# A change to a kernel

A Trainium2 kernel in raw Bass. Each change is traced through the code before it is run; then its result is given, and at the end why.

## The inputs

From the reference program:

~~~python
kernel_name = 'mk_gnn_resnorm_d2_gnn_r32_d3fb3a'
~~~

The reference program's inputs, by name, type and shape:

~~~text
x: float32 [3125, 128]
src: int32 [103125]
dst: int32 [103125]
edge_attr_64: float32 [103125, 64]
edge_weight: float32 [103125]
L1_gnn_W_node: float32 [128, 128]
L1_gnn_W_edge: float32 [128, 64]
L1_gnn_a: float32 [4, 96]
~~~

## The kernel

This version passes the check below. Parts that the changes do not touch are left out, as marked.

~~~python
from contextlib import ExitStack
import numpy as np
import concourse.bass as bass
from concourse import mybir
F32, BF16, F16, I32, I16 = (mybir.dt.float32, mybir.dt.bfloat16, mybir.dt.float16, mybir.dt.int32, mybir.dt.int16)
ALU, ACT = mybir.AluOpType, mybir.ActivationFunctionType
AX = mybir.AxisListType
P = 128
N, D, E, DE = 3125, 128, 103125, 64
H, HD = 4, 32
NB = -(-N // P)
NL = N - (NB - 1) * P
NP = NB * P
RS = 112
SH = 31
HE = SH * P
NH = -(-E // HE)
NG = NH // 2
SG = 2 * SH
NT = NH * SH
LP, LU = divmod(E - (NH - 1) * HE, SH)
RW = -(-E // P)
RF, RL = divmod(E, RW)
LAYERS = 3
GW = D + 2 * H
MW = D + H + 1
TBL = NP + 2 * P
EPS = 1e-5
BANK = 512
BPB = BANK // P
U = 64
HP = U // 2
W1, WR = 375, 275
assert W1 * WR == E and RF == P - 1 and RL >= U
HIP = NB + 1
REC = 6
NCH = -(-NB // 4)
PC = 5
NPC = NB // PC
RING = 6
UNITS = [(k, u, min(2, SH - u)) for k in range(2) for u in range(0, SH, 2)]
CHUNKS = [UNITS[i:i + BPB] for i in range(0, len(UNITS), BPB)]
NC = len(CHUNKS)
NE = NG * NC
EPRE = 3 * NC
EPB = 4
ER = 4
DR = 5
RR = 3
LB = 4
SETS = U // 4
UP = float(2 ** 14)
FAR = -float(2 ** 127)
GONE = 3.0e38
TPG = 5
SPH = -(-SH // TPG)
TG = -(-SH // 4)
CUT = (0, 12, 24, 25)
assert NE - EPRE == EPB * 20 and NPC * PC == NB
def build(nc, x, src, dst, edge_attr, edge_weight, w_node, w_edge, att, out):
    ctx = ExitStack()
    def dram(name, shape, dt):
        return nc.dram_tensor(name, shape, dt, kind="Internal").ap()
    rec_d = dram("rec_d", (P * RW + U, REC), BF16)
    adj = dram("adj", (NB, P, HIP * P), F32)
    lh_d = dram("lh_d", (NB, P, 2 * U * 2), BF16)
# ... lines 67 to 70 left out
    with ctx:
        def sb(name, shape, dt, c=ctx):
            return c.enter_context(nc.sbuf_tensor(name, shape, dt))
        ident, ones = sb("ident", [P, P], F32), sb("ones", [P, P], F32)
        iota_lo, iota_hi = sb("iota_lo", [P, P], BF16), sb("iota_hi", [P, HIP], BF16)
        Jb, J16 = sb("Jb", [P, U], BF16), sb("J16", [P, U], F16)
# ... lines 77 to 92 left out
        with ExitStack() as early:
# ... lines 94 to 106 left out
                nrow, rowf = sb("nrow", [P, NB], F32, c), sb("rowf", [P, NB], F32, c)
                cnt, offf = sb("cnt", [P, NB], F32, c), sb("offf", [P, NB], F32, c)
                rowi = sb("rowi", [P, NB], I32, c)
                drow = sb("drow", [P, DR, W1], I32, c)
            with ExitStack() as c:
                L = [sb(f"L{i}", [P, HP, P], BF16, c) for i in range(LB)]
                Hw = [sb(f"Hw{i}", [P, 3, HP, 2, HIP], BF16, c) for i in range(2)]
                Hh = sb("Hh", [P, 2, HP, HIP], BF16, c)
                recs = sb("recs", [P, RR, U, REC], BF16, c)
                Z = sb("Z", [P, 2, 5, P], BF16, c)
                dup = sb("dup", [P, 3, 5, U, 2], BF16, c)
                rows = [sb(f"rows{i}", [P, 8, BPB, P], F32, c) for i in range(2)]
        with ExitStack() as c:
            pieces = sb("pieces", [P, RING, PC, BANK], F32, c)
            yT, x1T = sb("yT", [P, 2, BANK], F32, c), sb("x1T", [P, 2, BANK], F32, c)
            xb = sb("xb", [P, NB, D], F32, c)
            src_t = sb("src_t", [P, NT], I32, c)
# ... lines 124 to 141 left out
            g_m, g_e = sb("g_m", [P, NB, H], F32, c), sb("g_e", [P, NB, H], F32, c)
            g_num = sb("g_num", [P, NB, MW], F32, c)
        mid.close()
        with ExitStack() as c:
            Att = [sb(f"Att{i}", [P, H * NB, P], F32, c) for i in range(2)]
            Lq = [sb(f"Lq{i}", [P, HP, P], F16, c) for i in range(2)]
            Hq = sb("Hq", [P, 2, HP, HIP], F16, c)
            Hx = [sb(f"Hx{i}", [P, 2, HP, H, HIP], F16, c) for i in range(2)]
            lhd = sb("lhd", [P, 3, 2, U, 2], BF16, c)
            zr = sb("zr", [P, 3, U, H], F32, c)
            am = sb("am", [P, 2, H, U], F32, c)
            am2, ex = sb("am2", [P, 2, H, U], F32, c), sb("ex", [P, 2, H, U], F32, c)
            Z16 = sb("Z16", [P, 2, 2, H, P], F16, c)
            wdup = sb("wdup", [P, 2, 2 * H, U, 2], F16, c)
            mx, sm = sb("mx", [P, 2, H], F32, c), sb("sm", [P, 3, H], F32, c)
            fm, fe = sb("fm", [P, 2, 2, H], F32, c), sb("fe", [P, 2, 2, H], F32, c)
            miss = sb("miss", [P, NB], F32, c)
            scale = sb("scale", [P, NB, H], F32, c)
            oT, on = sb("oT", [P, P], F32, c), sb("on", [P, D], F32, c)
        bank = [ctx.enter_context(nc.psum_tensor(f"bank{i}", [P, BANK], F32)) for i in range(8)]
# ... lines 162 to 171 left out
        s = {n: ctx.enter_context(nc.semaphore(n)) for n in names}
# ... lines 173 to 175 left out
        ANY_LAYERS = [("spmm", g_x[l], g_x[l + 1], 2) for l in range(LAYERS)]
        ANY_ATT = [("max", g_h, g_max, 3), ("sum", g_h, g_sum, 3)]
        passes = ANY_LAYERS + ANY_ATT
        def edge_tiles(eng, tiles, edges, signal):
            full = NH - 1
            split = lambda a: a.rearrange("p (h u) -> p h u", u=SH)
            eng.dma_start(split(tiles)[:, 0:full, :],
                          edges[0:full * HE].rearrange("(h p u) -> p h u", p=P, u=SH)).then_inc(signal, 16)
            last = edges[full * HE:E]
            eng.dma_start(tiles[0:LP, full * SH:NT], last[0:LP * SH].rearrange("(p u) -> p u", u=SH)).then_inc(signal, 16)
            eng.dma_start(tiles[LP:LP + 1, full * SH:full * SH + LU],
                          last[LP * SH:LP * SH + LU].rearrange("(o u) -> o u", o=1)).then_inc(signal, 16)
        def blocks_of(c):
            return range(4 * c, min(NB, 4 * c + 4))
        block = ctx.enter_context(nc.Block())
        @block.sync
        def _(sp):
            sp.wait_ge(s["clears"], 4)
            firsts = dst[0:E].rearrange("(r w) -> r w", w=W1)[:, 0:1]
            for k in range(3):
                r0, r1 = k * P, min(WR, (k + 1) * P)
                sp.dma_start(fcol[0:r1 - r0, k:k + 1], firsts[r0:r1, :], allow_slow_non_contiguous=True).then_inc(s["ld_f"], 16)
            def load_rows(a, t, n):
                sp.dma_start(a[0:RS, 0:RW], e_rows(t)[0:RS, :]).then_inc(s[n], 16)
                sp.dma_start(a[RS:RF, 0:RW], e_rows(t)[RS:RF, :]).then_inc(s[n], 16)
                sp.dma_start(a[RF:RF + 1, 0:RL], e_rest(t)).then_inc(s[n], 16)
# ... lines 202 to 207 left out
            for h in range(H):
                sp.dma_start(acat[h * HD:(h + 1) * HD, :, h], att[h, :].rearrange("(k d) -> d k", k=3),
                             allow_slow_non_contiguous=True).then_inc(s["ld_wt"], 16)
            sp.dma_start(wn[:, :], w_node).then_inc(s["ld_wt"], 16)
            for k in range(2):
                sp.dma_start(we2[:, k, :], w_edge).then_inc(s["ld_wt"], 16)
            def load_attr(g):
                buf, last = g % 2, g == NG - 1
                view = edge_attr[g * (SG * P):g * (SG * P) + (HE if last else SG * P), :]\
                    .rearrange("(k p u) d -> k p (u d)", p=P, u=SH)
                for k in range(1 if last else 2):
                    sp.dma_start(ea[:, buf, k, :, :].rearrange("p u d -> p (u d)"), view[k]).then_inc(s[f"ea{buf}"], 16)
                if last:
                    rest = edge_attr[(NH - 1) * HE:E, :]
                    sp.dma_start(ea[0:LP, buf, 1, :, :].rearrange("p u d -> p (u d)"),
                                 rest[0:LP * SH, :].rearrange("(p u) d -> p (u d)", u=SH)).then_inc(s[f"ea{buf}"], 16)
                    sp.dma_start(ea[LP:LP + 1, buf, 1, 0:LU, :].rearrange("p u d -> p (u d)"),
                                 rest[LP * SH:LP * SH + LU, :].rearrange("(o u) d -> o (u d)", o=1)).then_inc(s[f"ea{buf}"], 16)
# ... lines 226 to 235 left out
                .then_inc(s["rec_out"], 16)
            for g in range(2, EPRE // NC + 2):
                sp.wait_ge(s["eaT_ps"], (g - 1) * NC)
                load_attr(g)
            def store_dup(j):
                sp.wait_ge(s["dup_sb"], j + 1)
                sp.dma_start(lh_d[j, :, :], dup[:, j % 3, 0:2, :, :].rearrange("p q u k -> p (q u k)")).then_inc(s[f"dup{j % 3}"], 16)
            def adjacency():
                store_dup(0)
                store_dup(1)
                for j in range(NB):
                    if j + 2 < NB:
                        store_dup(j + 2)
                    g = (j + 9) // 2
                    if j % 2 == 1 and EPRE // NC + 2 <= g < NG:
                        sp.wait_ge(s["eaT_ps"], (g - 1) * NC)
                        load_attr(g)
                    sp.wait_ge(s["oct_sb"], 8 * (j + 1))
                    for c in range(2):
                        for d in range(2):
                            r0 = c * U + d * HIP
                            d0 = d * U + c * HP
                            sp.dma_start(adj[j, d0:d0 + HP, :].rearrange("d (i n) -> i d n", n=P),
                                         rows[j % 2][r0:r0 + HIP, :, :, :].rearrange("i o v n -> i (o v) n")).then_inc(s[f"adj{j % 2}"], 16)
            def load_piece(n):
                c, q = n // NPC % NCH, n % NPC
                if n >= RING:
                    sp.wait_ge(s["pc_used"], n - RING + 1)
                w = len(blocks_of(c)) * P
                sp.dma_start(pieces[:, n % RING, :, 0:w], adj[q * PC:(q + 1) * PC, :, c * BANK:c * BANK + w].rearrange("j p n -> p j n"))\
                    .then_inc(s[f"pc{n % RING}"], 16)
            def load_half(h):
                b = h % 4
                if h >= 4:
                    sp.wait_ge(s["p4_ps"], (h - 3) * SPH)
                sp.dma_start(lob[:, b, :], slp[0, h * SH:(h + 1) * SH, :].rearrange("(o t) e -> o (t e)", o=1)
                             .broadcast_to([P, HE])).then_inc(s[f"bc{b}"], 16)
                for v in range(4):
                    n = len(range(v, SH, 4))
                    sp.dma_start(hib[32 * v:32 * v + 32, b, 0:n, :], slp[1, h * SH + v:h * SH + v + 4 * n - 3:4, :]
                                 .rearrange("(o t) e -> o t e", o=1).broadcast_to([32, n, P])).then_inc(s[f"bh{b}"], 16)
            def layers():
                sp.wait_ge(s["elog_sb"], NG)
                sp.wait_ge(s["adj0"], 64 * (NB - NB // 2))
                sp.wait_ge(s["adj1"], 64 * (NB // 2))
                for k in range(3):
                    sp.wait_ge(s[f"dup{k}"], 16 * len(range(k, NB, 3)))
                for n in range(RING):
                    load_piece(n)
# ... lines 285 to 300 left out
            def store_half(h):
                sp.wait_ge(s["z_ready"], h + 1)
                a = elog[:, h * SH:(h + 1) * SH, :]
                n = P if h < NH - 1 else LP
                sp.dma_start(z_d[h * HE:h * HE + n * SH, :].rearrange("(p u) f -> p (u f)", u=SH),
                             a[0:n, :, :].rearrange("p u f -> p (u f)")).then_inc(s["z_out"], 16)
                if h == NH - 1:
                    sp.dma_start(z_d[E - LU:E, :].rearrange("(o u) f -> o (u f)", o=1),
                                 a[LP:LP + 1, 0:LU, :].rearrange("p u f -> p (u f)")).then_inc(s["z_out"], 16)
            def scores():
                sp.wait_ge(s["z_pad"], 1)
                sp.dma_start(z_d[E:E + U, :].rearrange("(o u) f -> o (u f)", o=1),
                             sel[0:1, 0:2, :, :].rearrange("p k u h -> p (k u h)")[:, 0:U * 2].rearrange("p (o n) -> p o n", o=1)
                             .broadcast_to([1, 2, U * 2])).then_inc(s["pad_out"], 16)
                for h in range(NH):
                    if h + 3 < NH:
                        load_half(h + 3)
                    store_half(h)
            def attention():
                for j in range(NB):
                    if j >= 3:
                        sp.wait_ge(s["hx_ready"], 2 * (j - 2))
                    else:
                        sp.wait_ge(s["z_out"], 16 * (NH + 1))
                    sp.dma_start(lhd[:, j % 3, :, :, :].rearrange("p q u k -> p (q u k)"), lh_d[j, :, :]).then_inc(s[f"lhd{j % 3}"], 16)
                for k in range(3):
                    b0, b1 = CUT[k], CUT[k + 1]
# ... lines 328 to 333 left out
            def any_path():
# ... lines 335 to 343 left out
                for t in g_x + [g_h, g_max, g_sum]:
                    w = t.shape[1]
                    sp.dma_start(t.rearrange("(p r) w -> p r w", p=P), g_zero[:, 0:w].rearrange("p (o w) -> p o w", o=1)
                                 .broadcast_to([P, TBL // P, w])).then_inc(s["g_zeroed"], 16)
                sp.wait_ge(s["g_zeroed"], 16 * (LAYERS + 4))
                sp.wait_ge(s["ld_x"], 48)
# ... lines 350 to 373 left out
        def _(pool):
# ... lines 375 to 393 left out
            pool.iota(iota_lo[:, :], pattern=[[1, P]], base=0, channel_multiplier=0,
                      allow_small_or_imprecise_dtypes=True).then_inc(c, 1)
            pool.iota(iota_hi[:, :], pattern=[[1, HIP]], base=0, channel_multiplier=0,
                      allow_small_or_imprecise_dtypes=True).then_inc(c, 1)
            turned = Jb[:, :].rearrange("p (o c v) -> p o c v", c=2, v=BPB)
            steps = [[-BPB, 8], [-HP, 2], [-1, BPB]]
# ... lines 400 to 407 left out
            pool.wait_ge(c, 14)
            pool.tensor_copy(J16[:, :], Jb[:, :]).then_inc(c, 1)
            for base, sign in ((0, 1), (31, -1)):
                pool.wait_ge(s["lane_set"], 1 + (sign < 0))
# ... lines 412 to 420 left out
            def adjacency():
                pool.wait_ge(s["off_ready"], 1)
                pool.wait_ge(s["rec_out"], 32)
                for j in range(NB):
                    if j >= RR:
                        pool.wait_ge(s["z_dve"], j - RR + 1)
                        pool.wait_ge(s["z_act"], j - RR + 1)
                    pool.indirect_dma_start(out=recs[:, j % RR, :, :].rearrange("p u f -> p (u f)"), out_offset=None, in_=rec_d,
                                            in_offset=bass.IndirectOffsetOnAxis(ap=off[:, j:j + 1], axis=0))\
                        .then_inc(s[f"recs{j % RR}"], 16)
            def attention():
                pool.wait_ge(s["z_out"], 16 * (NH + 1))
                for j in range(NB):
                    if j >= 3:
                        pool.wait_ge(s["s1_sb"], j - 2)
                    pool.indirect_dma_start(out=zr[:, j % 3, :, :].rearrange("p u f -> p (u f)"), out_offset=None, in_=z_d,
                                            in_offset=bass.IndirectOffsetOnAxis(ap=off[:, j:j + 1], axis=0))\
                        .then_inc(s[f"zr{j % 3}"], 16)
            def any_tiles(k):
                kind, table, result, gathers = passes[k]
                n0 = k * NT
                with pool.Fori(0, NT) as t:
                    pool.wait_ge(s["g_keys"], t + (n0 + 1))
                    pool.sem_inc(s["g_armed"], 1)
                    def gather(rows, t_, col, w):
                        pool.indirect_dma_start(out=rows[:, 0:w], out_offset=None, in_=t_,
                                                in_offset=bass.IndirectOffsetOnAxis(ap=g_ki[:, col:col + 1], axis=0))\
                            .then_inc(s[f"g_in{k}"], 16)
# ... lines 449 to 456 left out
                    pool.indirect_dma_start(out=result, out_offset=bass.IndirectOffsetOnAxis(ap=g_so[:, 0:1], axis=0),
                                            in_=g_new[:, 0:result.shape[1]], in_offset=None).then_inc(s["g_out"], 16)
                    pool.wait_ge(s["g_out"], t * 16 + (n0 + 1) * 16)
                    pool.sem_inc(s["g_done"], 1)
            def any_path():
# ... lines 462 to 470 left out
                pool.iota(g_trash[:, :], pattern=[[0, 1]], base=NP + P, channel_multiplier=1,
                          allow_small_or_imprecise_dtypes=True).then_inc(g, 1)
                pool.wait_ge(g, 6)
                pool.affine_select(out=g_low[:, :], in_=g_low[:, :], compare_op=ALU.is_ge, fill=0.0, base=-1,
# ... lines 475 to 490 left out
        def _(pe):
# ... lines 492 to 495 left out
            pe.matmul(bank[2][:, 0:H], we2[:, :, :].rearrange("p k d -> p (k d)"), acat[:, 2, :],
                      start=True, stop=True).then_inc(s["wt_ps"], 1)
            pe.wait_ge(s["diag_ready"], 1)
            pe.matmul(bank[3][:, 0:3 * P], ones[:, :], diag[:, :, :].rearrange("p k n -> p (k n)"), start=True, stop=True)\
                .then_inc(s["fb_ps"], 1)
            pe.wait_ge(s["bad_sb"], 1)
            pe.matmul(bank[4][:, 0:1], ones[:, :], bad[:, 2:3], start=True, stop=True).then_inc(s["bad_ps"], 1)
            pe.wait_ge(s["wt_sb"], 1)
            def logits(q):
                if q < NE:
                    g, ci = divmod(q, NC)
                    if ci == 0:
                        pe.wait_ge(s[f"ea{g % 2}"], (g // 2 + 1) * 32 + (16 if g == NG - 1 else 0))
                    if q >= 2:
                        pe.wait_ge(s["eaT_sb"], q - 1)
# ... lines 511 to 526 left out
            def turn_records(j):
                pe.wait_ge(s["z_dve"], j + 1)
                pe.wait_ge(s["z_act"], j + 1)
                if j >= 1:
                    pe.wait_ge(s["dup_sb"], j)
                else:
                    pe.wait_ge(s["wt_sb"], 1)
                for q in range(5):
                    m = pe.matmul(bank[2][:, q * U:(q + 1) * U], Z[:, j % 2, q, :], Jb[:, :], start=True, stop=True)
                m.then_inc(s["j_ps"], 1)
            def octet(n, o):
                m = 4 * n + o
                if o == 0:
                    pe.wait_ge(s["lh_ready"], n + 1)
                if m >= 2:
                    pe.wait_ge(s["oct_sb"], m - 1)
                for i in range(8):
                    c, v = i % 2, i // 2
                    pp = o * 8 + c * BPB + v
                    for k in range(3):
                        mm = pe.matmul(bank[m % 2][c * U:c * U + 2 * HIP, v * P:(v + 1) * P],
                                       Hw[n % 2][:, k, pp, :, :].rearrange("p d i -> p (d i)"), L[n % LB][:, pp, :],
                                       start=(k == 0), stop=(k == 2), tile_position=(0, c * U))
                mm.then_inc(s["oct_ps"], 1)
            def adjacency():
                turn_records(0)
                turn_records(1)
                q = EPRE
                for j in range(NB):
                    for hf in range(2):
                        n = 2 * j + hf
                        octet(n, 0)
                        if q < NE + 2:
                            logits(q)
                            q += 1
                        octet(n, 1)
                        if q < NE + 2:
                            logits(q)
                            q += 1
                        octet(n, 2)
                        octet(n, 3)
                        if hf == 0 and j + 2 < NB:
                            turn_records(j + 2)
            def chunk_turned(l, c):
                n = l * NCH + c
                pe.wait_ge(s["yT_sb"], n + 1)
                if 2 <= n < 2 * NCH + 2:
                    pe.wait_ge(s["xb_sb"], n - 1)
                elif n >= 2:
                    pe.wait_ge(s["y3_sb"], n - 2 * NCH - 1)
                for k, b in enumerate(blocks_of(c)):
                    m = pe.transpose(bank[2 + n % 2][:, k * P:(k + 1) * P], yT[:, n % 2, k * P:(k + 1) * P], ident[:, :])
                m.then_inc(s["yt_ps"], 1)
            def x1_turned(c):
                pe.wait_ge(s["x1_ready"], c + 1)
                if c >= 1:
                    pe.wait_ge(s["x1T_sb"], c)
                for k, b in enumerate(blocks_of(c)):
                    m = pe.transpose(bank[4][:, k * P:(k + 1) * P], xs[:, b, :], ident[:, :])
                m.then_inc(s["x1T_ps"], 1)
            def node_products(c):
                pe.wait_ge(s["x1T_sb"], c + 1)
                if c >= 1:
                    pe.wait_ge(s["h_sb"], c)
                for k, b in enumerate(blocks_of(c)):
                    m = pe.matmul(bank[5 + k // 2][:, k % 2 * GW:(k % 2 + 1) * GW], x1T[:, c % 2, k * P:(k + 1) * P], wext[:, :],
                                  start=True, stop=True)
                m.then_inc(s["h_ps"], 1)
# ... lines 595 to 628 left out
            def turn_sources():
                pe.wait_ge(s["lohi_sb"], 1)
                for k in range(2):
                    for q in range(7):
                        n = k * 7 + q
                        r = min(P, NT - q * P)
                        if n >= 4:
                            pe.wait_ge(s["slt_sb"], n - 3)
                        pe.transpose(bank[4 + n % 4][0:r, 0:P], lohi_f[:, k, q * P:q * P + r], ident[:, :]).then_inc(s["lohi_ps"], 1)
# ... lines 638 to 655 left out
            def turn_weights(j):
                pe.wait_ge(s["zhi_sb"], j + 1)
                pe.wait_ge(s["zlo_sb"], j + 1)
                if j >= 1:
                    pe.wait_ge(s["wdup_sb"], j)
                if j >= 3:
                    pe.wait_ge(s["fin_sb"], j - 2)
                for q in range(2 * H):
                    m = pe.matmul(bank[6][:, q * U:(q + 1) * U], Z16[:, j % 2, q // H, q % H, :], J16[:, :], start=True, stop=True)
                m.then_inc(s["q_ps"], 1)
            def weights_set(j, q):
                n, i = 2 * j + q // 8, 16 * j + q
                if q % 8 == 0:
                    pe.wait_ge(s["hx_ready"], n + 1)
                if i >= 3:
                    pe.wait_ge(s["set_sb"], i - 2)
                for v in range(4):
                    pp = q % 8 * 4 + v
                    for k in range(2):
                        for d in range(2):
                            rows = slice(d * U, (d + 1) * U)
                            m = pe.matmul(bank[i % 3 * 2 + d][:, v * H * NB:(v + 1) * H * NB].rearrange("p (h i) -> p h i", h=H),
                                          Lq[n % 2][rows, pp, :], Hx[n % 2][rows, k, pp, :, 0:NB], start=(k == 0), stop=(k == 1))
                m.then_inc(s["set_ps"], 1)
            def product(j, lo, hi):
                if lo == 0:
                    pe.wait_ge(s["set_sb"], 16 * (j + 1))
                    if j >= 1:
                        pe.wait_ge(s["oT_sb"], j)
                for i in range(lo, hi):
                    for h in range(H):
                        m = pe.matmul(bank[7][h * HD:(h + 1) * HD, 0:P], xa[:, i, h * HD:(h + 1) * HD], Att[j % 2][:, h * NB + i, :],
                                      start=(i == 0), stop=(i == NB - 1), tile_position=(0, h * HD))
                if hi == NB:
                    m.then_inc(s["pr_ps"], 1)
            def turn_result(j):
                pe.wait_ge(s["oT_sb"], j + 1)
                pe.wait_ge(s["wdup_sb"], min(NB, j + 3))
                if j >= 1:
                    pe.wait_ge(s["fin_sb"], j)
                pe.transpose(bank[6][:, 0:P], oT[:, :], ident[:, :]).then_inc(s["t_ps"], 1)
            def attention():
                pe.wait_ge(s["p4_sb"], NH * SPH)
                turn_weights(0)
                for j in range(NB + 2):
                    for q in range(SETS):
                        if j < NB:
                            weights_set(j, q)
                        if 1 <= j <= NB:
                            product(j - 1, q * NB // SETS, (q + 1) * NB // SETS)
                        if q == 2 and j >= 2:
                            turn_result(j - 2)
                        if q == 8 and j + 1 < NB:
                            turn_weights(j + 1)
            def any_tiles(k):
                kind = passes[k][0]
                w = {"spmm": D, "max": H * P, "sum": MW}[kind]
                n0 = k * NT
                with pe.Fori(0, NT) as t:
                    pe.wait_ge(s["g_keys"], t + (n0 + 1))
                    pe.matmul(bank[0][:, 0:P], ones[:, :], g_diag[:, 0, :], start=True, stop=True).then_inc(s["g_bc"], 1)
                    pe.wait_ge(s["g_msgs"], t + (n0 + 1))
                    if kind == "max":
# ... lines 719 to 722 left out
            def any_path():
# ... lines 724 to 728 left out
                for b in range(NB):
# ... lines 730 to 733 left out
                    if b:
                        pe.wait_ge(s["g_hs"], b)
                    pe.matmul(bank[3][:, 0:GW], g_x1T[:, :], wext[:, :], start=True, stop=True).then_inc(s["g_h"], 1)
                for k in range(LAYERS, len(passes)):
                    any_tiles(k)
# ... lines 739 to 748 left out
        def _(act):
# ... lines 750 to 758 left out
            act.wait_ge(s["ld_w"], 48)
            act.copy(rec[:, :, 2], w_r[:, :]).then_inc(s["wp1"], 1)
            act.wait_ge(s["fb_ps"], 1)
            act.copy(fbs[:, :], bank[3][:, 0:WR]).then_inc(s["fb_sb"], 1)
            act.wait_ge(s["wr1"], 1)
            act.copy(rec[:, :, 3], wt[:, 0, :]).then_inc(s["wp2"], 1)
            act.wait_ge(s["wr2"], 1)
            act.copy(rec[:, :, 4], wt[:, 1, :]).then_inc(s["wp3"], 1)
            def logits(q):
                if q < NE:
# ... lines 769 to 784 left out
            def split_records(j):
                act.wait_ge(s[f"recs{j % RR}"], 16 * (j // RR + 1))
                act.wait_ge(s["clean"], 1)
                if j >= 2:
                    act.wait_ge(s["j_ps"], j - 1)
                for d in range(2):
                    rows = slice(d * U, (d + 1) * U)
                    m = act.copy(Z[rows, j % 2, 0:2, d * U:(d + 1) * U], recs[rows, j % RR, :, 0:2].rearrange("p u f -> p f u"))
                m.then_inc(s["z_act"], 1)
            def duplicate(j):
                act.wait_ge(s["j_ps"], j + 1)
                if j >= 3:
                    act.wait_ge(s["lh_ready"], 2 * (j - 2))
                    act.wait_ge(s[f"dup{j % 3}"], 16 * (j // 3))
                act.copy(dup[:, j % 3, :, :, :].rearrange("p q u k -> p (q u) k"),
                         bank[2][:, 0:5 * U].rearrange("p (n o) -> p n o", o=1).broadcast_to([P, 5 * U, 2])).then_inc(s["dup_sb"], 1)
            def octet(n, o):
                j, hf = divmod(n, 2)
                m = 4 * n + o
                if hf == 0 and o == 0 and j >= 2:
                    act.wait_ge(s[f"adj{j % 2}"], 64 * (j // 2))
                act.wait_ge(s["oct_ps"], m + 1)
                act.copy(rows[j % 2][0:U + 2 * HIP, hf * 4 + o, :, :].rearrange("p v n -> p (v n)"), bank[m % 2][0:U + 2 * HIP, :])\
                    .then_inc(s["oct_sb"], 1)
            def adjacency():
                split_records(0)
                split_records(1)
                duplicate(0)
                duplicate(1)
                q = EPRE
                for j in range(NB):
                    if j + 2 < NB:
                        split_records(j + 2)
                    for hf in range(2):
                        n = 2 * j + hf
                        octet(n, 0)
                        if q < NE + 2:
                            logits(q)
                            q += 1
                        octet(n, 1)
                        if q < NE + 2:
                            logits(q)
                            q += 1
                        octet(n, 2)
                        octet(n, 3)
                        if hf == 0 and j + 2 < NB:
                            duplicate(j + 2)
            def chunk_evacuated(n):
                w = len(blocks_of(n % NCH)) * P
                act.wait_ge(s["pc_used"], (n + 1) * NPC)
                if n == 0:
                    act.wait_ge(s["adj0"], 64 * (NB - NB // 2))
                    act.wait_ge(s["adj1"], 64 * (NB // 2))
                if n >= 2:
                    act.wait_ge(s["yt_ps"], n - 1)
                act.copy(yT[:, n % 2, 0:w], bank[n % 2][:, 0:w]).then_inc(s["yT_sb"], 1)
            def sources_turned():
                for n in range(14):
                    k, q = divmod(n, 7)
                    r = min(P, NT - q * P)
                    act.wait_ge(s["lohi_ps"], n + 1)
                    act.copy(slt[0:r, k, q, :], bank[4 + n % 4][0:r, 0:P]).then_inc(s["slt_sb"], 1)
            def squares_of(c):
                act.wait_ge(s["less_ready"], c + 1)
                for b in blocks_of(c):
                    m = act.activation(junk[:, :], xs[:, b, :], ACT.Square, bias=st[:, 0, b:b + 1], accum_out=st[:, 1, b:b + 1])
                    act.drain()
                act.sem_inc(s["squares"], 1)
                bs = blocks_of(c)
                act.wait_ge(s["var_ready"], c + 1)
                act.activation(st[:, 2, bs[0]:bs[-1] + 1], st[:, 1, bs[0]:bs[-1] + 1], ACT.Sqrt).then_inc(s["std_ready"], 1)
            def x1_turned(c):
                w = len(blocks_of(c)) * P
                act.wait_ge(s["x1T_ps"], c + 1)
                if c >= 2:
                    act.wait_ge(s["h_ps"], c - 1)
                act.copy(x1T[:, c % 2, 0:w], bank[4][:, 0:w]).then_inc(s["x1T_sb"], 1)
            def nodes_out(c):
                act.wait_ge(s["h_ps"], c + 1)
                if c >= 2:
                    act.wait_ge(s["part_ready"], c - 1)
                bs = blocks_of(c)
                for k in range(0, len(bs), 2):
                    n = min(2, len(bs) - k)
                    hp = bank[5 + k // 2][:, 0:n * GW].rearrange("p (b n) -> p b n", b=n)
                    act.copy(xa[:, bs[k]:bs[k] + n, :], hp[:, :, 0:D])
                    m = act.copy(sc8[:, c % 2, k:k + n, :], hp[:, :, D:GW])
                m.then_inc(s["h_sb"], 1)
# ... lines 873 to 889 left out
            def exps(j):
                act.wait_ge(s["s1_sb"], j + 1)
                if j >= 2:
                    act.wait_ge(s["q_ps"], j - 1)
                    act.wait_ge(s["zlo_sb"], j - 1)
                    act.wait_ge(s["scale_sb"], j - 1)
                act.activation(ex[:, j % 2, :, :], am2[:, j % 2, :, :], ACT.Exp)
                act.activation(fe[:, j % 2, :, :], fm[:, j % 2, :, :], ACT.Exp).then_inc(s["e_sb"], 1)
                act.drain()
                for d in range(2):
                    rows = slice(d * U, (d + 1) * U)
                    m = act.activation(Z16[rows, j % 2, 0, :, d * U:(d + 1) * U], ex[rows, j % 2, :, :], ACT.Copy, scale=UP)
                m.then_inc(s["zhi_sb"], 1)
            def duplicate_weights(j):
                act.wait_ge(s["q_ps"], j + 1)
                if j >= 2:
                    act.wait_ge(s["hx_ready"], 2 * (j - 1))
                act.copy(wdup[:, j % 2, :, :, :].rearrange("p q u k -> p (q u) k"),
                         bank[6][:, :].rearrange("p (n o) -> p n o", o=1).broadcast_to([P, BANK, 2])).then_inc(s["wdup_sb"], 1)
            def weights_set(j, q):
                i = 16 * j + q
                if q == 0 and j >= 2:
                    act.wait_ge(s["pr_ps"], j - 1)
                act.wait_ge(s["set_ps"], i + 1)
                p0 = q % 2 * HP + q // 2 * BPB
                o = Att[j % 2][:, :, :].rearrange("p i (d q) -> p d i q", d=2)[:, :, :, p0:p0 + BPB]
                for d in range(2):
                    m = act.copy(o[:, d, :, :], bank[i % 3 * 2 + d][:, 0:4 * H * NB].rearrange("p (q i) -> p i q", q=4))
                m.then_inc(s["set_sb"], 1)
            def result_evacuated(j):
                act.wait_ge(s["pr_ps"], j + 1)
                if j >= 1:
                    act.wait_ge(s["t_ps"], j)
                act.copy(oT[:, :], bank[7][:, 0:P]).then_inc(s["oT_sb"], 1)
            def last_norm(k):
                act.wait_ge(s["less_ready"], NCH + k + 1)
                for b in range(CUT[k], CUT[k + 1]):
                    act.activation(junk[:, :], xs[:, b, :], ACT.Square, bias=st[:, 0, b:b + 1], accum_out=st[:, 1, b:b + 1])
                    act.drain()
                act.sem_inc(s["squares"], 1)
                act.wait_ge(s["var_ready"], NCH + k + 1)
                act.activation(st[:, 2, CUT[k]:CUT[k + 1]], st[:, 1, CUT[k]:CUT[k + 1]], ACT.Sqrt).then_inc(s["std_ready"], 1)
            def attention():
                act.wait_ge(s["z_out"], 16 * (NH + 1))
                act.wait_ge(s["clean"], 2)
                exps(0)
                exps(1)
                duplicate_weights(0)
                for j in range(NB + 2):
                    for q in range(SETS):
                        if j < NB:
                            weights_set(j, q)
                        if q == 0 and j >= 2:
                            result_evacuated(j - 2)
                        if q == 3 and j + 2 < NB:
                            exps(j + 2)
                        if q == 9 and j + 1 < NB:
                            duplicate_weights(j + 1)
                    for k in range(3):
                        if j == CUT[k + 1] + 1:
                            last_norm(k)
            def any_path():
# ... lines 952 to 955 left out
                for b in range(NB):
                    act.wait_ge(s["g_T"], b + 1)
                    if b:
                        act.wait_ge(s["g_h"], b)
                    act.copy(g_x1T[:, :], bank[2][:, 0:P]).then_inc(s["g_Ts"], 1)
                    act.wait_ge(s["g_h"], b + 1)
                    act.copy(hx[:, b, :], bank[3][:, 0:GW]).then_inc(s["g_hs"], 1)
                with act.Fori(0, NT) as t:
                    act.wait_ge(s["g_arg"], t + 1)
# ... lines 965 to 978 left out
        def _(dve):
# ... lines 980 to 1033 left out
                    m = dve.scalar_tensor_tensor(out=Z[rows, j % 2, 2:5, d * U:(d + 1) * U],
                                                 in0=ids[rows, :].rearrange("p (o u) -> p o u", o=1).broadcast_to([U, 3, U]),
                                                 scalar=dnode[rows, j:j + 1], in1=r[rows, :, 2:5].rearrange("p u f -> p f u"),
                                                 op0=ALU.is_equal, op1=ALU.mult)
                m.then_inc(s["z_dve"], 1)
            pair_lo = iota_lo[:, :].rearrange("p (o n k) -> p o n k", o=1, k=2).broadcast_to([P, HP, P // 2, 2])
            pair_hi = iota_hi[:, :].rearrange("p (o n k) -> p o n k", o=1, k=2).broadcast_to([P, HP, HIP // 2, 2])
            def spread(a, n):
                return a.rearrange("p u (o k) -> p u o k", o=1).broadcast_to([a.shape[0], HP, n, 2])
            def one_hots(n):
                j, hf = divmod(n, 2)
                us = slice(hf * HP, (hf + 1) * HP)
                if hf == 0:
                    dve.wait_ge(s["dup_sb"], j + 1)
                if n >= LB:
                    dve.wait_ge(s["oct_ps"], 4 * (n - LB + 1))
                dve.tensor_tensor(L[n % LB][:, :, :].rearrange("p u (n k) -> p u n k", k=2), pair_lo, spread(dup[:, j % 3, 0, us, :], P // 2),
                                  ALU.is_equal)
                dve.tensor_tensor(Hh[:, n % 2, :, :].rearrange("p u (n k) -> p u n k", k=2), pair_hi,
                                  spread(dup[:, j % 3, 1, us, :], HIP // 2), ALU.is_equal)
                dve.drain()
                if n >= 2:
                    dve.wait_ge(s["oct_ps"], 4 * (n - 1))
                for k in range(3):
                    for d in range(2):
                        rows = slice(d * U, (d + 1) * U)
                        m = dve.tensor_tensor(Hw[n % 2][rows, k, :, d, :].rearrange("p u (n k) -> p u n k", k=2),
                                              Hh[rows, n % 2, :, :].rearrange("p u (n k) -> p u n k", k=2),
                                              spread(dup[rows, j % 3, 2 + k, us, :], HIP // 2), ALU.mult)
                m.then_inc(s["lh_ready"], 1)
            def adjacency():
                dve.wait_ge(s["rec_out"], 32)
                dve.wait_ge(s["off_ready"], 1)
                for i in range(2):
                    dve.memset(Hw[i][:, :, :, :, :], 0.0)
                dve.memset(Z[:, :, :, :], 0.0)
                for i in range(2):
                    dve.memset(bank[i][:, :], 0.0)
                dve.drain()
                dve.sem_inc(s["clean"], 1)
                mask_records(0)
                mask_records(1)
                for j in range(NB):
                    if j + 2 < NB:
                        mask_records(j + 2)
                    one_hots(2 * j)
                    one_hots(2 * j + 1)
# ... lines 1081 to 1096 left out
            def lanes(h):
                dve.wait_ge(s[f"bc{h % 4}"], 16 * (h // 4 + 1))
                dve.tensor_scalar(lob[:, h % 4, :], lob[:, h % 4, :], lane[:, 0:1], None, ALU.is_equal)
                dve.wait_ge(s[f"bh{h % 4}"], 64 * (h // 4 + 1))
                dve.tensor_scalar(hib[:, h % 4, :, :], hib[:, h % 4, :, :], lane_h[:, 0:1], None, ALU.is_equal)\
                    .then_inc(s["lt_ready"], 1)
# ... lines 1103 to 1218 left out
            def weighted(n):
                j, hf = divmod(n, 2)
                us = slice(hf * HP, (hf + 1) * HP)
                if hf == 0:
                    dve.wait_ge(s[f"lhd{j % 3}"], 16 * (j // 3 + 1))
                    dve.wait_ge(s["wdup_sb"], j + 1)
                if n >= 2:
                    dve.wait_ge(s["set_ps"], 8 * (n - 1))
                dve.tensor_tensor(Lq[n % 2][:, :, :].rearrange("p u (n k) -> p u n k", k=2), pair_lo, spread(lhd[:, j % 3, 0, us, :], P // 2),
                                  ALU.is_equal)
                dve.tensor_tensor(Hq[:, n % 2, :, :].rearrange("p u (n k) -> p u n k", k=2), pair_hi,
                                  spread(lhd[:, j % 3, 1, us, :], HIP // 2), ALU.is_equal)
                dve.drain()
                for k in range(2):
                    for h in range(H):
                        m = dve.tensor_tensor(Hx[n % 2][:, k, :, h, :].rearrange("p u (n k) -> p u n k", k=2),
                                              Hq[:, n % 2, :, :].rearrange("p u (n k) -> p u n k", k=2),
                                              spread(wdup[:, j % 2, k * H + h, us, :], HIP // 2), ALU.mult)
                m.then_inc(s["hx_ready"], 1)
            def finish(j):
                dve.wait_ge(s["t_ps"], j + 1)
                dve.tensor_tensor(on[:, :].rearrange("p (h d) -> p h d", h=H), bank[6][:, 0:P].rearrange("p (h d) -> p h d", h=H),
                                  scale[:, j, :].rearrange("p (h o) -> p h o", o=1).broadcast_to([P, H, HD]), ALU.mult).then_inc(s["fin_sb"], 1)
                dve.drain()
                dve.scalar_tensor_tensor(out=xs[:, j, :], in0=on[:, :], scalar=1.0, in1=xs[:, j, :], op0=ALU.mult, op1=ALU.add,
                                         accum_out=st[:, 0, j:j + 1])
                dve.drain()
            def last_norm(k):
                b0, b1 = CUT[k], CUT[k + 1]
                less, var, std, inv = (st[:, i, b0:b1] for i in range(4))
                dve.tensor_scalar(less, less, -1.0 / D, None, ALU.mult).then_inc(s["less_ready"], 1)
                dve.wait_ge(s["squares"], NCH + k + 1)
                dve.tensor_scalar(var, var, 1.0 / D, EPS, ALU.mult, ALU.add).then_inc(s["var_ready"], 1)
                dve.wait_ge(s["std_ready"], NCH + k + 1)
                dve.reciprocal(inv, std)
                dve.drain()
                for b in range(b0, b1):
                    dve.tensor_scalar(xs[:, b, :], xs[:, b, :], st[:, 0, b:b + 1], st[:, 3, b:b + 1], ALU.add, ALU.mult)\
                        .then_inc(s["y_sb"], 1)
# ... lines 1258 to 1418 left out
INPUTS = ["x", "src", "dst", "edge_attr_64", "edge_weight", "L1_gnn_W_node", "L1_gnn_W_edge", "L1_gnn_a"]
def kernel(**inputs):
# ... lines 1421 to 1424 left out
    for name in INPUTS:
        a = np.ascontiguousarray(inputs[name])
        arrays[f"in_{name}"] = a
        args.append(nc.dram_tensor(f"in_{name}", a.shape, mybir.dt.from_np(a.dtype), kind="ExternalInput").ap())
    out = nc.dram_tensor("out", (N, D), F32, kind="ExternalOutput").ap()
# ... lines 1430 to 1433 left out
~~~

## The check

Each version is built for the chip and then run in the instruction-level simulator with its race detector on. The run must end, and the outputs must be finite and agree with the reference within bounds. A version can fail by a data race, a semaphore race, a deadlock, NaN or inf, wrong values, a read of memory that it has not written, or a refusal by the build. The simulator fills memory that was never written with NaN and refuses most reads of bytes that still belong to an earlier tile.

## Change 1, to the kernel above

~~~diff
--- before.py
+++ after.py
@@ -49,6 +49,7 @@
 RR = 3
 LB = 4
 SETS = U // 4
+LATE = 2
 UP = float(2 ** 14)
 FAR = -float(2 ** 127)
 GONE = 3.0e38
@@ -110,11 +111,11 @@
                 drow = sb("drow", [P, DR, W1], I32, c)
             with ExitStack() as c:
                 L = [sb(f"L{i}", [P, HP, P], BF16, c) for i in range(LB)]
-                Hw = [sb(f"Hw{i}", [P, 3, HP, 2, HIP], BF16, c) for i in range(2)]
-                Hh = sb("Hh", [P, 2, HP, HIP], BF16, c)
+                Hw = [sb(f"Hw{i}", [P, HP, 3, 2, HIP], BF16, c) for i in range(2)]
+                Hh = sb("Hh", [P, U, HIP], BF16, c)
                 recs = sb("recs", [P, RR, U, REC], BF16, c)
                 Z = sb("Z", [P, 2, 5, P], BF16, c)
-                dup = sb("dup", [P, 3, 5, U, 2], BF16, c)
+                dup, dupw = sb("dup", [P, 3, 2, U, 2], BF16, c), sb("dupw", [P, 3, U, 3, 2], BF16, c)
                 rows = [sb(f"rows{i}", [P, 8, BPB, P], F32, c) for i in range(2)]
         with ExitStack() as c:
             pieces = sb("pieces", [P, RING, PC, BANK], F32, c)
@@ -145,14 +146,14 @@
         with ExitStack() as c:
             Att = [sb(f"Att{i}", [P, H * NB, P], F32, c) for i in range(2)]
             Lq = [sb(f"Lq{i}", [P, HP, P], F16, c) for i in range(2)]
-            Hq = sb("Hq", [P, 2, HP, HIP], F16, c)
+            Hq = sb("Hq", [P, U, HIP], F16, c)
             Hx = [sb(f"Hx{i}", [P, 2, HP, H, HIP], F16, c) for i in range(2)]
             lhd = sb("lhd", [P, 3, 2, U, 2], BF16, c)
             zr = sb("zr", [P, 3, U, H], F32, c)
             am = sb("am", [P, 2, H, U], F32, c)
             am2, ex = sb("am2", [P, 2, H, U], F32, c), sb("ex", [P, 2, H, U], F32, c)
             Z16 = sb("Z16", [P, 2, 2, H, P], F16, c)
-            wdup = sb("wdup", [P, 2, 2 * H, U, 2], F16, c)
+            wdup = sb("wdup", [P, 2, 2, U, H, 2], F16, c)
             mx, sm = sb("mx", [P, 2, H], F32, c), sb("sm", [P, 3, H], F32, c)
             fm, fe = sb("fm", [P, 2, 2, H], F32, c), sb("fe", [P, 2, 2, H], F32, c)
             miss = sb("miss", [P, NB], F32, c)
@@ -239,7 +240,7 @@
                 load_attr(g)
             def store_dup(j):
                 sp.wait_ge(s["dup_sb"], j + 1)
-                sp.dma_start(lh_d[j, :, :], dup[:, j % 3, 0:2, :, :].rearrange("p q u k -> p (q u k)")).then_inc(s[f"dup{j % 3}"], 16)
+                sp.dma_start(lh_d[j, :, :], dup[:, j % 3, :, :, :].rearrange("p q u k -> p (q u k)")).then_inc(s[f"dup{j % 3}"], 16)
             def adjacency():
                 store_dup(0)
                 store_dup(1)
@@ -532,7 +533,8 @@
                 else:
                     pe.wait_ge(s["wt_sb"], 1)
                 for q in range(5):
-                    m = pe.matmul(bank[2][:, q * U:(q + 1) * U], Z[:, j % 2, q, :], Jb[:, :], start=True, stop=True)
+                    o = bank[2][:, q * U:(q + 1) * U] if q < 2 else bank[2][:, 2 * U:5 * U].rearrange("p (u k) -> p u k", k=3)[:, :, q - 2]
+                    m = pe.matmul(o, Z[:, j % 2, q, :], Jb[:, :], start=True, stop=True)
                 m.then_inc(s["j_ps"], 1)
             def octet(n, o):
                 m = 4 * n + o
@@ -545,7 +547,7 @@
                     pp = o * 8 + c * BPB + v
                     for k in range(3):
                         mm = pe.matmul(bank[m % 2][c * U:c * U + 2 * HIP, v * P:(v + 1) * P],
-                                       Hw[n % 2][:, k, pp, :, :].rearrange("p d i -> p (d i)"), L[n % LB][:, pp, :],
+                                       Hw[n % 2][:, pp, k, :, :].rearrange("p d i -> p (d i)"), L[n % LB][:, pp, :],
                                        start=(k == 0), stop=(k == 2), tile_position=(0, c * U))
                 mm.then_inc(s["oct_ps"], 1)
             def adjacency():
@@ -661,7 +663,8 @@
                 if j >= 3:
                     pe.wait_ge(s["fin_sb"], j - 2)
                 for q in range(2 * H):
-                    m = pe.matmul(bank[6][:, q * U:(q + 1) * U], Z16[:, j % 2, q // H, q % H, :], J16[:, :], start=True, stop=True)
+                    m = pe.matmul(bank[6][:, :].rearrange("p (k u h) -> p k u h", k=2, h=H)[:, q // H, :, q % H],
+                                  Z16[:, j % 2, q // H, q % H, :], J16[:, :], start=True, stop=True)
                 m.then_inc(s["q_ps"], 1)
             def weights_set(j, q):
                 n, i = 2 * j + q // 8, 16 * j + q
@@ -701,9 +704,9 @@
                     for q in range(SETS):
                         if j < NB:
                             weights_set(j, q)
-                        if 1 <= j <= NB:
-                            product(j - 1, q * NB // SETS, (q + 1) * NB // SETS)
-                        if q == 2 and j >= 2:
+                        if 1 <= j <= NB and q >= LATE:
+                            product(j - 1, (q - LATE) * NB // (SETS - LATE), (q - LATE + 1) * NB // (SETS - LATE))
+                        if q == 1 and j >= 2:
                             turn_result(j - 2)
                         if q == 8 and j + 1 < NB:
                             turn_weights(j + 1)
@@ -797,7 +800,9 @@
                     act.wait_ge(s["lh_ready"], 2 * (j - 2))
                     act.wait_ge(s[f"dup{j % 3}"], 16 * (j // 3))
                 act.copy(dup[:, j % 3, :, :, :].rearrange("p q u k -> p (q u) k"),
-                         bank[2][:, 0:5 * U].rearrange("p (n o) -> p n o", o=1).broadcast_to([P, 5 * U, 2])).then_inc(s["dup_sb"], 1)
+                         bank[2][:, 0:2 * U].rearrange("p (n o) -> p n o", o=1).broadcast_to([P, 2 * U, 2]))
+                act.copy(dupw[:, j % 3, :, :, :].rearrange("p u q k -> p (u q) k"),
+                         bank[2][:, 2 * U:5 * U].rearrange("p (n o) -> p n o", o=1).broadcast_to([P, 3 * U, 2])).then_inc(s["dup_sb"], 1)
             def octet(n, o):
                 j, hf = divmod(n, 2)
                 m = 4 * n + o
@@ -904,7 +909,7 @@
                 act.wait_ge(s["q_ps"], j + 1)
                 if j >= 2:
                     act.wait_ge(s["hx_ready"], 2 * (j - 1))
-                act.copy(wdup[:, j % 2, :, :, :].rearrange("p q u k -> p (q u) k"),
+                act.copy(wdup[:, j % 2, :, :, :, :].rearrange("p q u h k -> p (q u h) k"),
                          bank[6][:, :].rearrange("p (n o) -> p n o", o=1).broadcast_to([P, BANK, 2])).then_inc(s["wdup_sb"], 1)
             def weights_set(j, q):
                 i = 16 * j + q
@@ -937,10 +942,10 @@
                 duplicate_weights(0)
                 for j in range(NB + 2):
                     for q in range(SETS):
+                        if q == 0 and j >= 2:
+                            result_evacuated(j - 2)
                         if j < NB:
                             weights_set(j, q)
-                        if q == 0 and j >= 2:
-                            result_evacuated(j - 2)
                         if q == 3 and j + 2 < NB:
                             exps(j + 2)
                         if q == 9 and j + 1 < NB:
@@ -1037,9 +1042,13 @@
                                                  op0=ALU.is_equal, op1=ALU.mult)
                 m.then_inc(s["z_dve"], 1)
             pair_lo = iota_lo[:, :].rearrange("p (o n k) -> p o n k", o=1, k=2).broadcast_to([P, HP, P // 2, 2])
-            pair_hi = iota_hi[:, :].rearrange("p (o n k) -> p o n k", o=1, k=2).broadcast_to([P, HP, HIP // 2, 2])
+            pair_hi = iota_hi[:, :].rearrange("p (o n k) -> p o n k", o=1, k=2).broadcast_to([P, U, HIP // 2, 2])
             def spread(a, n):
-                return a.rearrange("p u (o k) -> p u o k", o=1).broadcast_to([a.shape[0], HP, n, 2])
+                return a.rearrange("p u (o k) -> p u o k", o=1).broadcast_to([a.shape[0], a.shape[1], n, 2])
+            def beside(a, n):
+                return a.rearrange("p u (o n k) -> p u o n k", o=1, k=2).broadcast_to([a.shape[0], HP, n, HIP // 2, 2])
+            def inside(a):
+                return a.rearrange("p u q (o k) -> p u q o k", o=1).broadcast_to([a.shape[0], HP, a.shape[2], HIP // 2, 2])
             def one_hots(n):
                 j, hf = divmod(n, 2)
                 us = slice(hf * HP, (hf + 1) * HP)
@@ -1049,17 +1058,16 @@
                     dve.wait_ge(s["oct_ps"], 4 * (n - LB + 1))
                 dve.tensor_tensor(L[n % LB][:, :, :].rearrange("p u (n k) -> p u n k", k=2), pair_lo, spread(dup[:, j % 3, 0, us, :], P // 2),
                                   ALU.is_equal)
-                dve.tensor_tensor(Hh[:, n % 2, :, :].rearrange("p u (n k) -> p u n k", k=2), pair_hi,
-                                  spread(dup[:, j % 3, 1, us, :], HIP // 2), ALU.is_equal)
+                if hf == 0:
+                    dve.tensor_tensor(Hh[:, :, :].rearrange("p u (n k) -> p u n k", k=2), pair_hi, spread(dup[:, j % 3, 1, :, :], HIP // 2),
+                                      ALU.is_equal)
                 dve.drain()
                 if n >= 2:
                     dve.wait_ge(s["oct_ps"], 4 * (n - 1))
-                for k in range(3):
-                    for d in range(2):
-                        rows = slice(d * U, (d + 1) * U)
-                        m = dve.tensor_tensor(Hw[n % 2][rows, k, :, d, :].rearrange("p u (n k) -> p u n k", k=2),
-                                              Hh[rows, n % 2, :, :].rearrange("p u (n k) -> p u n k", k=2),
-                                              spread(dup[rows, j % 3, 2 + k, us, :], HIP // 2), ALU.mult)
+                for d in range(2):
+                    rows = slice(d * U, (d + 1) * U)
+                    m = dve.tensor_tensor(Hw[n % 2][rows, :, :, d, :].rearrange("p u q (n k) -> p u q n k", k=2),
+                                          beside(Hh[rows, us, :], 3), inside(dupw[rows, j % 3, us, :, :]), ALU.mult)
                 m.then_inc(s["lh_ready"], 1)
             def adjacency():
                 dve.wait_ge(s["rec_out"], 32)
@@ -1226,14 +1234,13 @@
                     dve.wait_ge(s["set_ps"], 8 * (n - 1))
                 dve.tensor_tensor(Lq[n % 2][:, :, :].rearrange("p u (n k) -> p u n k", k=2), pair_lo, spread(lhd[:, j % 3, 0, us, :], P // 2),
                                   ALU.is_equal)
-                dve.tensor_tensor(Hq[:, n % 2, :, :].rearrange("p u (n k) -> p u n k", k=2), pair_hi,
-                                  spread(lhd[:, j % 3, 1, us, :], HIP // 2), ALU.is_equal)
+                if hf == 0:
+                    dve.tensor_tensor(Hq[:, :, :].rearrange("p u (n k) -> p u n k", k=2), pair_hi, spread(lhd[:, j % 3, 1, :, :], HIP // 2),
+                                      ALU.is_equal)
                 dve.drain()
                 for k in range(2):
-                    for h in range(H):
-                        m = dve.tensor_tensor(Hx[n % 2][:, k, :, h, :].rearrange("p u (n k) -> p u n k", k=2),
-                                              Hq[:, n % 2, :, :].rearrange("p u (n k) -> p u n k", k=2),
-                                              spread(wdup[:, j % 2, k * H + h, us, :], HIP // 2), ALU.mult)
+                    m = dve.tensor_tensor(Hx[n % 2][:, k, :, :, :].rearrange("p u h (n k) -> p u h n k", k=2),
+                                          beside(Hq[:, us, :], H), inside(wdup[:, j % 2, k, us, :, :]), ALU.mult)
                 m.then_inc(s["hx_ready"], 1)
             def finish(j):
                 dve.wait_ge(s["t_ps"], j + 1)
~~~

### Trace

1. Hunks in order.
- `LATE = 2`: new constant.
- Shapes: `Hw` becomes [P, HP, 3, 2, HIP]; `Hh` [P, U, HIP], one slot; `dup` [P, 3, 2, U, 2] plus new `dupw` [P, 3, U, 3, 2].
- `Hq` becomes [P, U, HIP]; `wdup` [P, 2, 2, U, H, 2].
- `store_dup`: source is the whole `dup` slot.
- `turn_records`: outputs q = 2..4 go to `bank[2]` columns 128..319 at step 3.
- PE `octet`: `Hw` index order.
- `turn_weights`: outputs in `bank[6]` as (k u h), step 4.
- PE `attention`: `product` runs from q = 2 over 14 steps; `turn_result` at q == 1.
- `duplicate`: two copies, `dup_sb` on the second.
- `duplicate_weights`: new `wdup` view.
- ACT `attention`: `result_evacuated` before `weights_set` at q == 0.
- `pair_hi`, `spread`, new `beside`, `inside`.
- `one_hots`, `weighted`: `Hh`/`Hq` built once per j; multiplies merged.

2. Sizes. NB = 25, HIP = 26, U = 64, HP = 32, SETS = 16. `Hh` holds 64·26 elements before and after; `dup` + `dupw` hold 768 + 1152 = 1920 = 3·5·64·2; `wdup` 2048 both ways; `Hw`, `Hq` unchanged. No growth. The `dup` slot is 2·64·2 = 256 elements, equal to the row of `lh_d` (`2 * U * 2`).

3. Do the strided matmul outputs damage each other? Each has `start=True, stop=True`. The Trainium skill, PSUM — Partial Sum Buffer, states that a first matmul clears bits over the bank but not data, and that a strided output touches only the columns it addresses, at a cost in speed. Each column is written once, in fp32. In `bank[2]` weight q−2 at index u lands at 128 + 3u + (q−2); the copy reads `2 * U:5 * U` into `"p (u q) k"`, index 3u + q. In `bank[6]` the column is 256k + 4u + h; `wdup` is viewed `(q u h)`, the same order, 512 columns. Both agree.

4. Does `dup_sb` on the second copy cover the first copy, into `dup`? The same skill page gives the ScalarE queue as strict FIFO and ties an engine-attached increment to completion. Readers of `dup` (`store_dup`, `one_hots`) and the next writer of `bank[2]` (`pe.wait_ge(s["dup_sb"], j)`) wait on that count, still one per j. The two copies write different tensors and only read `bank[2]`. Reuse of `dupw` slot j%3: `act.wait_ge(s["lh_ready"], 2 * (j - 2))`; for j = 3 it waits for 2, after n = 0, 1, the readers of slot 0; for j = 24 it waits for 44, after n = 42, 43 of j = 21. `dupw` is written by `duplicate(j)` before `dve.wait_ge(s["dup_sb"], j + 1)`.

5. `Hh` is now single: does the write at n = 2j race with the reads at n = 2j−1? The VectorE order is: multiplies of n = 2j−1 reading `Hh[rows, 32:64]`, then `mask_records(j + 3 − 1)` when in range, the `L` op, then the write of all of `Hh`; the `dve.drain()` comes only after that write. Before the change slot n%2 was rewritten at n+2, with the drain of n+1 in between. Now, unless a wait in between implies completion of the read, the write-after-read rests on queue order alone. The waits: `dup_sb` ≥ j+1 follows `lh_ready` ≥ 2(j−2) only; `oct_ps` ≥ 4(n−3) follows `lh_ready` ≥ n−3. Neither covers n−1. `mask_records` is partly left out, so a drain there cannot be counted, and for j = 23, 24 it is not called. The skill page VectorE: DVE Perf Modes warns of same-engine read-after-write, and states that one intervening DVE op removes it; here the writer comes later in a FIFO queue, with the `L` op between. On the engine the read has streamed before the write starts. The printed `finish` relies on drains only for read-after-write. This is the weakest ordering in the change.

6. The same for `Hq`: the write at n = 2j follows the reads of n = 2j−1. Waits before it: `wdup_sb` ≥ j+1 follows `hx_ready` ≥ 2(j−1), `set_ps` ≥ 8(n−1) follows `hx_ready` ≥ n−1, which covers up to n−2. The `Lq` op lies between, and the VectorE `attention` loop is left out. Read-after-write is closed by the `dve.drain()` kept after the write; at hf = 1 the data was drained at hf = 0.

7. Values and legality of merged multiplies. Output `Hw[rows, u, q, d, (n k)]` has shape [64, 32, 3, 13, 2]; `beside` gives `Hh[u, i]` repeated over q, `inside` gives `dupw[u, q, k]` repeated over n. Four free dims as written. Output: u step 156 = 3·52, so (u q) merge and (n k) merge. `beside`: u, zero step, 26 contiguous, three dims. `inside`: u step 6 = 3·2, so (u q), zero step, k: three dims. For `Hx[:, k]`: fully contiguous; `wdup` u step 8 = 4·2 merges too. For `tensor_tensor` the operand layout has three free dims. All operands start on the same partition, 0 or 64. PE reads `Hw[:, pp, k, :, :]`, 52 contiguous elements; the off-diagonal d stays zero from the `memset`. `pair_hi` at U matches the [P, 64, 13, 2] output.

8. `product` ranges: (q−2)·25//14: q = 2 gives 0..1, q = 3 gives 1..3, q = 9 gives 12..14, q = 15 gives 23..25. `lo == 0` only once, `hi == NB` only once, no empty range, so `pr_ps` rises once per j.

9. Deadlock in the new order? PE at trip j: `weights_set(j,0)`, `(j,1)`, `turn_result(j−2)` needing `oT_sb` ≥ j−1, `wdup_sb` ≥ min(25, j+1), `fin_sb` ≥ j−2. ACT at trip j first runs `result_evacuated(j−2)`: `pr_ps` ≥ j−1 came at PE trip j−1, q = 15, needing `set_sb` ≥ 16(j−1) and `oT_sb` ≥ j−2, both from earlier ACT trips; `t_ps` ≥ j−2 came at PE trip j−1, q = 1. `wdup_sb` j+1 came at ACT trip j−1, q = 9. For j = 2: `pr_ps` 1, then `oT_sb` 1, `wdup_sb` 3 from `duplicate_weights(2)` at trip 1. `product(j−1, 0)` needs `set_sb` ≥ 16j and `oT_sb` ≥ j−1, both given before ACT's `weights_set(j,0)`. Trip 26: `result_evacuated(24)` needs `pr_ps` 25, `t_ps` 24 from trip 25; `turn_result(24)` follows. `turn_result` keeps its place relative to `turn_weights` and `hx_ready` waits (q = 0, 8), so no cycle arises with VectorE.

10. Banks 6 and 7 and `oT` keep their waits: `oT_sb`, `t_ps`, `wdup_sb`, `fin_sb` are unchanged in count. `Att` reuse is still held by `act.wait_ge(s["pr_ps"], j - 1)`.

11. Weighing. No certain fault was found in layouts, counts or waits. Possible ones, by first met: a build refusal of five-dim or strided operands (they merge to three free dims), then a flagged write-after-read on `Hh` at n = 2. The riskiest access is the rewrite of `Hh`, ordered by the VectorE FIFO with the `L[n % LB]` op between, its reads closed by `dve.drain()`. The version is expected to pass, with a data race the main alternative.

Verdict before the run: it passes the check (chance of passing: 62 in 100).

### Result

The version failed with a data race.

~~~text
RaceCondition: Single-core race (core 0)
WRITE(Hh) without proper synchronization with prior op READ(Hh) which is DVE instruction #89, but this WRITE is only synchronized with DVE instructions through #88.
Prior Instruction I-26426 : DVE TensorTensor out=[dt.bfloat16@Hw1_set:[[4992, 64], [52, 96], [1, 26]]] in=[dt.bfloat16@Hh_set+832:[[1664, 64], [26, 32], [0, 3], [1, 26]], dt.bfloat16@dupw_set+192:[[1152, 64], [2, 96], [0, 13], [1, 2]]] op=AluOpType.mult 
Current Instruction I-26435 : DVE TensorTensor out=[dt.bfloat16@Hh_set:[[1664, 128], [1, 1664]]] in=[dt.bfloat16@iota_hi_set:[[26, 128], [0, 64], [1, 26]], dt.bfloat16@dup_set+384:[[768, 128], [2, 64], [0, 13], [1, 2]]] op=AluOpType.is_equal 
~~~

## Trying a fix

Step 5 found this fault: instruction #89 is the d = 0 multiply at n = 1, reading `Hh` from 832, and the flagged write is j = 1, n = 2, synchronized only through #88. Step 6 names the same slip on `Hq`. A drain must precede each write.

~~~diff
--- before.py
+++ after.py
@@ -1060,4 +1060,5 @@
                                   ALU.is_equal)
                 if hf == 0:
+                    dve.drain()
                     dve.tensor_tensor(Hh[:, :, :].rearrange("p u (n k) -> p u n k", k=2), pair_hi, spread(dup[:, j % 3, 1, :, :], HIP // 2),
                                       ALU.is_equal)
@@ -1236,4 +1237,5 @@
                                   ALU.is_equal)
                 if hf == 0:
+                    dve.drain()
                     dve.tensor_tensor(Hq[:, :, :].rearrange("p u (n k) -> p u n k", k=2), pair_hi, spread(lhd[:, j % 3, 1, :, :], HIP // 2),
                                       ALU.is_equal)
~~~

Each new drain stands after both multiplies of n = 2j−1 and before the rewrite, so all earlier reads of `Hh` and `Hq` are complete. It changes no count and takes no space, and it waits only on earlier VectorE work, so it closes no cycle. The run stopped early, so the attention part with its reordered `turn_result` and `result_evacuated` is still untested; its recounted waits hold, and that remainder is the main risk. Chance of passing: 88 in 100.

The patched version passed the check.

The pass confirms that the added order closes the reported race and that nothing later in the checked run fails; the patched version was not run on a chip. The patch cures the fault and keeps one buffer. "A drain must precede each write" is too strong: for `Hh` a VectorE wait on `lh_ready` ≥ 2j before the rewrite could serve. For `Hq` the sentence "Step 6 names the same slip" is false, because the printed wait on `wdup_sb` already gives the order. `duplicate_weights(j)` waits for `q_ps` ≥ j+1, and for j ≥ 1 the PE issues `turn_weights(j)` in trip j−1 at q = 8, after `weights_set(j - 1, 8)` has waited for `hx_ready` ≥ 2j. The reads of n = 2j−1 are thus complete when `wdup_sb` reaches j+1, so the second drain is not needed for them. No run tested the version without it.

## Why change 1 failed

The message and the repair together show that VectorE queue order alone does not satisfy the check between a read and a later write of the same bytes, and that a drain between them does. In the original kernel slot `n % 2` was rewritten at n+2, behind the drain of n+1. On a chip the harm is unclear: the Trainium skill, VectorE: DVE Perf Modes, measures stale data for a same-engine read-after-write, which is not this case.

The trace in hindsight. Step 5 found the pair and showed that no wait covers it ("Neither covers n−1"), then closed it with "On the engine the read has streamed before the write starts." That was assumed: the one-op remark it leans on concerns read-after-write. At n = 2 the `oct_ps` wait does not even run, as `n >= LB` fails. Step 11's "its reads closed by `dve.drain()`" covers only the reads after the write, not those of n = 1 before it. Step 5's remark that `finish` relies on drains "only for read-after-write" was also too narrow: its last `dve.drain()` lies between the read of `on` and the rewrite of `on` in the next `finish`. Step 5 also says that `dup_sb` ≥ j+1 follows `lh_ready` ≥ 2(j−2) "only"; for j ≥ 2 the PE order of `turn_records(j)` after the octets of n = 2(j−2) raises that to 2j−3, which still does not cover n = 2j−1. Step 6 made a like slip for `Hq`: it counted only the `hx_ready` wait inside `duplicate_weights` and missed the one that the PE passes before `turn_weights(j)`, so it saw a gap where `wdup_sb` ≥ j+1 already covers the reads.

To carry over. When a change removes a slot from a buffer that VectorE both reads and rewrites, find the drain between the last read and the rewrite, or a wait before the rewrite that covers that read, directly or through other engines; if only queue order remains, expect a reported race.
